# A change to a kernel

A Trainium2 kernel in raw Bass for eight cores. Each change is traced through the code before it is run; then its result is given, and at the end why.

## The inputs

From the reference program:

~~~python
kernel_name = 'mk_seq_postln_d1_jaxref_1024_255f34'
def setup_inputs(seed: int = 0):
    np.random.seed(seed)
    _w = jnp.asarray
    def _L0_attn_setup():
        import jax, jax.numpy as jnp
        import numpy as np
        D_MODEL = 1024
        N_HEADS = 16
        D_HEAD = D_MODEL // N_HEADS
        BLOCK = 128
        B, T = (2, 2048)
        def _flash_attention(Q, K, V, block_size, scale):
            Bb, H, Tt, d = Q.shape
            n_blocks = Tt // block_size
            Kb = K.reshape(Bb, H, n_blocks, block_size, d).transpose(2, 0, 1, 3, 4)
            Vb = V.reshape(Bb, H, n_blocks, block_size, d).transpose(2, 0, 1, 3, 4)
            starts = jnp.arange(n_blocks) * block_size
            q_pos = jnp.arange(Tt)
            def step(carry, xs):
                m, l, acc = carry
                kb, vb, st = xs
                scores = scale * jnp.einsum('bhtd,bhsd->bhts', Q, kb)
                kv_pos = st + jnp.arange(block_size)
                future = kv_pos[None, :] > q_pos[:, None]
                scores = jnp.where(future[None, None], -jnp.inf, scores)
                m_new = jnp.maximum(m, jnp.max(scores, axis=-1, keepdims=True))
                p = jnp.exp(scores - m_new)
                corr = jnp.exp(m - m_new)
                l = corr * l + jnp.sum(p, axis=-1, keepdims=True)
                acc = corr * acc + jnp.einsum('bhts,bhsd->bhtd', p, vb)
                return ((m_new, l, acc), None)
            m0 = jnp.full((Bb, H, Tt, 1), -jnp.inf, dtype=jnp.float32)
            l0 = jnp.zeros((Bb, H, Tt, 1), dtype=jnp.float32)
            a0 = jnp.zeros((Bb, H, Tt, d), dtype=jnp.float32)
            (m, l, acc), _ = jax.lax.scan(step, (m0, l0, a0), (Kb, Vb, starts))
            return acc / jnp.maximum(l, 1e-12)
        key = jax.random.key(seed)
        ks = jax.random.split(key, 5)
        x = jax.random.normal(ks[0], (B, T, D_MODEL), dtype=jnp.float32)
        def init_w(k):
            return jax.random.normal(k, (D_MODEL, D_MODEL), dtype=jnp.float32) / np.sqrt(D_MODEL).astype(np.float32)
        return {'x': x, 'Wq': init_w(ks[1]), 'Wk': init_w(ks[2]), 'Wv': init_w(ks[3]), 'Wo': init_w(ks[4])}
    _L0_attn_in = _L0_attn_setup()
    def _L0_ffn_setup():
        import jax, jax.numpy as jnp
        import numpy as np
        DIM = 1024
        HIDDEN = 3072
        SCALE = 1.0 / 127.0
        def _dequant(w_int, dtype):
            return w_int.astype(dtype) * jnp.asarray(SCALE, dtype)
        key = jax.random.key(seed)
        k_x, k_g, k_u, k_d = jax.random.split(key, 4)
        x = jax.random.normal(k_x, (4, 2048, DIM), dtype=jnp.float32)
        w_gate = jax.random.randint(k_g, (HIDDEN, DIM), -127, 128, dtype=jnp.int32)
        w_up = jax.random.randint(k_u, (HIDDEN, DIM), -127, 128, dtype=jnp.int32)
        w_down = jax.random.randint(k_d, (DIM, HIDDEN), -127, 128, dtype=jnp.int32)
        return {'x': x, 'w_gate': w_gate, 'w_up': w_up, 'w_down': w_down}
    _L0_ffn_in = _L0_ffn_setup()
    _d = {
        "L0_attn_x": _L0_attn_in["x"],
        "L0_attn_Wq": _L0_attn_in["Wq"],
        "L0_attn_Wk": _L0_attn_in["Wk"],
        "L0_attn_Wv": _L0_attn_in["Wv"],
        "L0_attn_Wo": _L0_attn_in["Wo"],
        "L0_ffn_w_gate": _L0_ffn_in["w_gate"],
        "L0_ffn_w_up": _L0_ffn_in["w_up"],
        "L0_ffn_w_down": _L0_ffn_in["w_down"],
    }
    _x0 = _d["L0_attn_x"]
    _d["L0_attn_x"] = jax.random.normal(jax.random.fold_in(jax.random.key(seed), 1), (4, 4096, 1024), dtype=_x0.dtype)
    del _x0
    return _d
~~~

## The kernel

This version passes the check below. Parts that the changes do not touch are left out, as marked.

~~~python
import numpy as np
import ml_dtypes
from contextlib import ExitStack
import concourse.bass as bass
import concourse.mybir as mybir
from concourse.bass_utils import run_bass_kernel_spmd
F32 = mybir.dt.float32
BF16 = mybir.dt.bfloat16
I32 = mybir.dt.int32
AF = mybir.ActivationFunctionType
AX = mybir.AxisListType
ALU = mybir.AluOpType
SBUF_BASE = 16512
FULL_CFG = dict(D=1024, NH=16, DH=64, HID=3072, T=4096, B=4,
                SCALE=0.125, QSCALE=1.0 / 127.0, EPS=1e-5)
# ... lines 16 to 33 left out
    def inc(self, instr, k=1):
        instr.then_inc(self.h, k)
        self.n += k
        return self.n
def wait(engine, sem, value):
    if value > 0:
        engine.wait_ge(sem.h, value)
def bank_steps(g):
    steps = []
    for kb in range(8 * g):
# ... lines 44 to 47 left out
    for base, m in ((own, 0), (oth, 1)):
        steps.append(([(base + 1, 128, 384, 0), (base + 3, 384, 128, 384)], (m, 384)))
    steps.append(([(own + 2, 256, 256, 0), (oth + 2, 256, 256, 256)], (2, 256)))
    return steps
def build_program(cfg):
    D, NH, HID, T = cfg["D"], cfg["NH"], cfg["HID"], cfg["T"]
    NCH = D // 128
    NHC = HID // 128
    TOWN = T // 2
    NTS = T // 512
    NBANK = TOWN // 512
    NPASS = NH // 2
    NTT = TOWN // 128
# ... lines 61 to 63 left out
    QS = cfg["QSCALE"]
    VW = 4 * 65
    EPS = float(cfg["EPS"])
    nc = bass.Bass("TRN2", target_bir_lowering=False, num_devices=1)
    pe, dve, act, pool, sp_q = nc.tensor, nc.vector, nc.scalar, nc.gpsimd, nc.sync
    xP = nc.dram_tensor("xP", [NTS, 128, NCH * 512], F32, kind="ExternalInput").ap()
    xtok = nc.dram_tensor("xtok", [TOWN, D], F32, kind="ExternalInput").ap()
    wqP = nc.dram_tensor("wqP", [NPASS, 128, NCH * 128], F32, kind="ExternalInput").ap()
    wkP = nc.dram_tensor("wkP", [NPASS, 128, NCH * 128], F32, kind="ExternalInput").ap()
    wvP = nc.dram_tensor("wvP", [NPASS // 2, 128, NCH * 256], F32, kind="ExternalInput").ap()
    woP = nc.dram_tensor("woP", [128, NCH * D], F32, kind="ExternalInput").ap()
    wguP = nc.dram_tensor("wguP", [NHC, 128, 2 * D], I32, kind="ExternalInput").ap()
    wdP = nc.dram_tensor("wdP", [128, NHC * D], I32, kind="ExternalInput").ap()
# ... lines 77 to 79 left out
    yout = nc.dram_tensor("yout", [TOWN, D], F32, kind="ExternalOutput").ap()
    linvd = nc.dram_tensor("linvd", [NPASS * NBANK, 1024], F32, kind="Internal").ap()
    wgub = nc.dram_tensor("wgub", [NHC, 128, 2 * D], BF16, kind="Internal").ap()
    wdb = nc.dram_tensor("wdb", [128, NHC * D], BF16, kind="Internal").ap()
    KB = 1024
    st = ExitStack()
    with st:
# ... lines 87 to 100 left out
        xb = [at_a(f"xb{i}", [128, NCH * 512], BF16) for i in range(NTS)]
        at_a = region(A0)
        x1 = [at_a(f"x1_{t}", [128, D], F32) for t in range(NTT)]
        at_b = region(B0)
        ofm = at_b("ofm", [128, NCH * TOWN], BF16)
        wkq = [at_b(f"wkq{i}", [128, NCH * 128], BF16) for i in range(4)]
        wkb, wqb = [wkq[2], wkq[0]], [wkq[3], wkq[1]]
        wvb = [at_b(f"wvb{i}", [128, NCH * 256], BF16) for i in range(2)]
        at_b = region(B0 + 32 * KB)
        wob = at_b("wob", [128, NCH * D], BF16)
        at_b = region(B0)
        wd = at_b("wd", [128, NHC * D], BF16)
        at_c = region(C0)
        kbuf = [at_c(f"kbuf{i}", [128, T], BF16) for i in range(2)]
        qbuf = [at_c(f"qbuf{i}", [128, TOWN], BF16) for i in range(2)]
        vbuf = [at_c(f"vbuf{i}", [128, 32 * VW], BF16) for i in range(2)]
        at_c = region(C0)
        ybf = [at_c(f"ybf{i}", [128, D], BF16) for i in range(3)]
# ... lines 119 to 124 left out
        wgu = [at_c(f"wgu{i}", [128, 2 * D], BF16) for i in range(NWB)]
# ... lines 126 to 147 left out
        s_pe = Sem(st, nc, "s_pe")
        s_dve = Sem(st, nc, "s_dve")
        s_act = Sem(st, nc, "s_act")
        s_ini = Sem(st, nc, "s_ini")
        s_xb = [Sem(st, nc, f"s_xb{i}") for i in range(NTS)]
        s_wk = [Sem(st, nc, f"s_wk{i}") for i in range(2)]
        s_wq = [Sem(st, nc, f"s_wq{i}") for i in range(2)]
        s_wv = [Sem(st, nc, f"s_wv{i}") for i in range(2)]
# ... lines 156 to 158 left out
        s_wo = Sem(st, nc, "s_wo")
        s_x1 = [Sem(st, nc, f"s_x1{i}") for i in range(4)]
# ... lines 161 to 170 left out
        for i in range(2):
            ones_at = vbuf[i][:, :].rearrange("p (k c) -> p k c", c=65)[:, :, 64:65]
# ... lines 173 to 175 left out
        wk_at, wq_at, wv_at = {}, {}, {}
        def load_wk(p):
            wk_at[p] = s_wk[p % 2].inc(pool.dma_start(wkb[p % 2][:, :], wkP[p]), 16)
        def load_wq(p):
            wq_at[p] = s_wq[p % 2].inc(pool.dma_start(wqb[p % 2][:, :], wqP[p]), 16)
        def load_wv(v):
            wv_at[v] = s_wv[v % 2].inc(pool.dma_start(wvb[v % 2][:, :], wvP[v]), 16)
        def load_x(ts):
            s_xb[ts].inc(pool.dma_start(xb[ts][:, :], xP[ts]), 16)
# ... lines 185 to 187 left out
        load_wv(0)
        for ts in range(1, NTS):
            load_x(ts)
        load_wk(1)
        load_wq(1)
        load_wv(1)
        att_ps = ExitStack()
        sps = [att_ps.enter_context(nc.psum_tensor(f"sps{i}", [128, 1024], F32))
               for i in range(2)]
        ops = att_ps.enter_context(nc.psum_tensor("ops", [65, 1024], F32))
        pp = [att_ps.enter_context(nc.psum_tensor(f"pp{i}", [128, 512], F32))
              for i in range(2)]
# ... lines 200 to 210 stand in the diff
            wait(pe, s_wk[p % 2], wk_at[p])
            wait(pe, s_xb[ts], 16)
            for c in range(NCH):
                mm = pe.matmul(pp[i][:, :], wkb[p % 2][:, c * 128:(c + 1) * 128],
                               xb[ts][:, c * 512:(c + 1) * 512],
                               start=(c == 0), stop=(c == NCH - 1))
                if c < NCH - 1:
                    yield 1.0
            s_pe.inc(mm)
            wait(dve, s_pe, s_pe.n)
            s_dve.inc(dve.tensor_copy(kbuf[p % 2][:, ts * 512:(ts + 1) * 512], pp[i][:, :]))
            pp_free[i] = s_dve.n
            k_ready[p] = s_dve.n
            yield 1.0
        def q_group(p, g):
            i = next_pp()
            wait(pe, s_dve, pp_free[i])
            wait(pe, s_wq[p % 2], wq_at[p])
            wait(pe, s_xb[2 * g], 16)
            for c in range(NCH):
                mm = pe.matmul(pp[i][:, :], wqb[p % 2][:, c * 128:(c + 1) * 128],
                               xb[2 * g][:, c * 512:(c + 1) * 512],
                               start=(c == 0), stop=(c == NCH - 1))
                if c < NCH - 1:
                    yield 1.0
            s_pe.inc(mm)
            wait(dve, s_pe, s_pe.n)
            s_dve.inc(dve.tensor_scalar_mul(qbuf[p % 2][:, g * 512:(g + 1) * 512],
                                            pp[i][:, :], cfg["SCALE"]))
            pp_free[i] = s_dve.n
            q_ready[p] = s_dve.n
            yield 1.0
        def v_group(v, ts, half):
            i = next_pp()
            wait(pe, s_dve, pp_free[i])
            wait(pe, s_wv[v % 2], wv_at[v])
            wait(pe, s_xb[ts], 16)
            for b in range(2):
                t0 = (2 * half + b) * 128
                for c in range(NCH):
                    mm = pe.matmul(pp[i][:, b * 256:(b + 1) * 256],
                                   xb[ts][:, c * 512 + t0:c * 512 + t0 + 128],
                                   wvb[v % 2][:, c * 256:(c + 1) * 256],
                                   start=(c == 0), stop=(c == NCH - 1))
                    if b == 0 or c < NCH - 1:
                        yield 0.52
            s_pe.inc(mm)
            wait(dve, s_pe, s_pe.n)
            kb = ts * 4 + half * 2
            dst = vbuf[v % 2][:, kb * VW:(kb + 2) * VW].rearrange(
                "p (k c) -> p k c", c=65)[:, :, 0:64]
            src = pp[i][:, :].rearrange("p (k c) -> p k c", c=64)
            s_dve.inc(dve.tensor_copy(dst, src))
# ... lines 264 to 337 stand in the diff
        act_c = [0]
        e8_free = [0]
        def squares(p, part):
            src = (kbuf[p % 2][:, 0:2048], kbuf[p % 2][:, 2048:4096], qbuf[p % 2][:, :])[part]
            wait(dve, s_dve, max(k_ready[p], q_ready.get(p, 0)))
            wait(dve, s_pe, sq_free[0])
            for h in range(2):
                s_dve.inc(dve.tensor_mul(sq[:, h * 1024:(h + 1) * 1024],
                                         src[:, h * 1024:(h + 1) * 1024],
                                         src[:, h * 1024:(h + 1) * 1024]))
            sq_at[0] = s_dve.n
        def norms(p, part):
            i = next_pp()
            wait(pe, s_dve, max(pp_free[i], sq_at[0], preset))
            for j in range(4):
                mm = pe.matmul(pp[i][32 * j:32 * j + 32, :], onesb[:, :],
                               sq[:, j * 512:(j + 1) * 512], start=True, stop=True)
            s_pe.inc(mm)
            sq_free[0] = s_pe.n
            wait(dve, s_pe, s_pe.n)
            s_dve.inc(dve.reduce_max(red[:, part:part + 1], pp[i][:, :], axis=AX.X))
            pp_free[i] = s_dve.n
            nrm_at[part] = s_dve.n
# ... lines 361 to 369 left out
        def gather_max(p):
            i = next_pp()
            wait(pe, s_dve, max(pp_free[i], sq_at[1]))
            e8_free[0] = s_pe.inc(pe.matmul(pp[i][:, 0:8], onesf[:, :], e8[:, :],
# ... lines 374 to 376 left out
            s_dve.inc(dve.reduce_max(kq[:, 0:2], pp[i][:, 0:8].rearrange(
                "p (a b) -> p a b", a=2), axis=AX.X))
            pp_free[i] = s_dve.n
            sq_at[1] = s_dve.n
        def roots(p):
# ... lines 382 to 386 left out
            c_ready[p] = s_dve.inc(dve.scalar_tensor_tensor(
                cbias[p % 2][:, 0:1], kq[:, 0:1], -1.0, kq[:, 1:2],
                op0=ALU.mult, op1=ALU.mult))
        pending = []
        tick = [0]
        pieces = [(wgub[n], wguP[n]) for n in range(NHC)]
        pieces += [(wdb[:, n * 2 * D:(n + 1) * 2 * D], wdP[:, n * 2 * D:(n + 1) * 2 * D])
                   for n in range(NHC // 2)]
        def convert_piece():
            if pieces:
                to, of = pieces.pop(0)
                wait(pool, s_pe, s_pe.n)
                s_cv.inc(pool.dma_start(to, of), 16)
        def wo_load(n):
            s_wo.inc(pool.dma_start(wob[:, n * D:(n + 1) * D], woP[:, n * D:(n + 1) * D]), 16)
        def x1_load(t, x_done):
            wait(pool, s_pe, x_done)
            s_x1[t // 4].inc(pool.dma_start(x1[t][:, :], xtok[t * 128:(t + 1) * 128, :]), 16)
        def x_done(tiles):
            for k, t in enumerate(range(2 * tiles[0], 2 * tiles[-1] + 2)):
                pending.append((tick[0] + 1 + 3 * k, lambda t=t, n=s_pe.n: x1_load(t, n)))
# ... lines 408 to 457 stand in the diff
            if ts % 2 == 0:
                for _ in q_group(0, ts // 2):
                    pass
            if ts < NTS - 1:
                for h in range(2):
                    for _ in v_group(0, ts, h):
                        pass
            if ts == NTS // 2:
                squares(0, 0)
            if ts == NTS // 2 + 1:
                norms(0, 0)
# ... lines 469 to 479 stand in the diff
        norms(0, 1)
        squares(0, 2)
        for _ in v_group(0, NTS - 1, 1):
# ... lines 483 to 489 stand in the diff
        for p in range(NPASS):
            for g in range(NBANK):
                bs = bank_steps(g)
                for n, (segs, mask) in enumerate(bs):
                    plan.append(dict(p=p, g=g, unit=p * NBANK + g, segs=segs, mask=mask,
                                     first=(n == 0), last=(n == len(bs) - 1),
                                     opens=(g == 0 and n == 0)))
        exp_at = {}
        pt_at = {}
        pv_at = {}
        evac_at = [0]
        wo_ready = {}
        def scores(j):
            s = plan[j]
            p, g = s["p"], s["g"]
            buf = sps[j % 2]
            kt, qt = kbuf[p % 2], qbuf[p % 2]
            if j >= 2:
                wait(pe, s_act, exp_at[j - 2])
            if s["opens"]:
                wait(pe, s_dve, max(k_ready[p], q_ready[p]))
            for kb, q0, w, so in s["segs"]:
                for h in range(2):
                    r = slice(64 * h, 64 * h + 64)
                    mm = pe.matmul(buf[:, h * 512 + so:h * 512 + so + w],
                                   kt[r, kb * 128:kb * 128 + 128],
                                   qt[r, g * 512 + q0:g * 512 + q0 + w],
                                   start=True, stop=True)
            s_pe.inc(mm)
            wait(act, s_pe, s_pe.n)
            if s["opens"]:
                wait(act, s_dve, c_ready[p])
# ... lines 522 to 524 left out
        def masks(j):
            s = plan[j]
            if s["mask"] is None:
                return
            kind, stride = s["mask"]
            wait(dve, s_act, exp_at[j])
            if j == 0:
                wait(dve, s_ini, s_ini.n)
            t = pt[j % NPT][:, :]
            m = mk[:, kind * 512:(kind + 1) * 512]
            if stride == 1:
                tv = t.rearrange("p (h q) -> p h q", h=2)[:, :, 0:128]
                mv_ = m[:, 0:256].rearrange("p (h q) -> p h q", h=2)
            else:
                tv = t.rearrange("p (h b q) -> p h b q", h=2, q=128)[:, :, 0:4:stride // 128, :]
                mv_ = m.rearrange("p (h b q) -> p h b q", h=2, q=128)
            s_dve.inc(dve.tensor_mul(tv, tv, mv_))
            pt_at[j] = (s_dve, s_dve.n)
        def values(j, half_turn, turn_of_heads):
            s = plan[j]
            p = s["p"]
            vt = vbuf[(p // 2) % 2]
            if half_turn == 0:
                wait(pe, pt_at[j][0], pt_at[j][1])
# ... lines 549 to 554 stand in the diff
                    h = half ^ turn_of_heads
                    r = slice(64 * half, 64 * half + 64)
                    c0 = kb * VW + (2 * (p % 2) + h) * 65
                    mm = pe.matmul(ops[:, h * 512 + q0:h * 512 + q0 + w],
                                   vt[r, c0:c0 + 65],
                                   pt[j % NPT][r, h * 512 + so:h * 512 + so + w],
                                   start=(s["first"] and half_turn == 0),
                                   stop=(s["last"] and half_turn == 1),
                                   skip_group_check=True)
            pv_at[j] = s_pe.inc(mm)
# ... lines 565 to 587 left out
        def unit_scale(u):
            k = 0
            p, g = u // NBANK, u % NBANK
            o = ostg[u % NOS]
            wait(dve, s_lb[k], s_lb[k].n)
            for h in range(2):
                s_dve.inc(dve.tensor_mul(
                    ofm[64 * h:64 * h + 64, p * TOWN + g * 512:p * TOWN + g * 512 + 512],
# ... lines 596 to 598 left out
            wo_ready[u] = s_dve.n
        def moments(t, h, ready):
            xv = x1[t][:, h * 512:(h + 1) * 512]
            wait(dve, s_dve, ready)
            s_dve.inc(dve.bn_stats(st6[t % 2][:, 6 * h:6 * h + 6], xv))
        def mean_var(t):
            m = mv[t]
            wait(dve, s_dve, s_dve.n)
            s_dve.inc(dve.bn_aggr(m[:, 0:2], st6[t % 2][:, :]))
            wait(dve, s_dve, s_dve.n)
            return s_dve.inc(dve.tensor_scalar_mul(m[:, 4:5], m[:, 0:1], -1.0))
        ybf_free = [0] * 3
        ybf_at, x1T_at, ln_ready = {}, {}, {}
        early_next = [0]
        over = [False]
        def rstd_early(t):
            m = mv[t]
            wait(act, s_dve, ln_ready[t])
            s_act.inc(act.activation(m[:, 5:6], m[:, 1:2], AF.Ln, bias=epsc[:, 0:1]))
            wait(act, s_act, s_act.n)
            ln_ready[t] = s_act.inc(act.activation(m[:, 2:3], m[:, 5:6], AF.Exp, scale=-0.5))
        def ybf_early(t):
            m = mv[t]
            wait(dve, s_act, ln_ready[t])
            s_dve.inc(dve.tensor_mul(m[:, 3:4], m[:, 4:5], m[:, 2:3]))
            wait(dve, s_dve, s_dve.n)
            wait(dve, s_pe, ybf_free[t % 3])
# ... lines 626 to 663 stand in the diff
            wait(pe, ybf_at[t][0], ybf_at[t][1])
            wait(pe, s_dve, pp_free[i])
            tp = pp[i][:, :].bitcast(BF16)
            for c in range(NCH):
                mm = pe.transpose(tp[:, c * 128:(c + 1) * 128],
                                  ybf[t % 3][:, c * 128:(c + 1) * 128], ident[:, :])
            ybf_free[t % 3] = s_pe.inc(mm)
            wait(dve, s_pe, s_pe.n)
            dst = x1T[g][:, :].rearrange("p (c q) -> p c q", c=NCH)[:, :, k * 128:(k + 1) * 128]
            n = s_dve.inc(dve.tensor_copy(dst, tp.rearrange("p (c q) -> p c q", c=NCH)))
            x1T_at[g] = (s_dve, n)
            pp_free[i] = n
            yield LAST
        def early_tiles():
            while early_next[0] < 8 and not over[0]:
                t = early_next[0]
                if (NPASS - 1) * NBANK + t // 4 not in wo_ready:
# ... lines 681 to 704 stand in the diff
            if done["last"]:
                u = done["unit"]
                unit_out(u, j)
                late = (6, 13) if done["g"] == NBANK - 1 else (8, 18)
                pending.append((tick[0] + late[0], lambda u=u: unit_recip(u)))
                pending.append((tick[0] + late[1], lambda u=u: unit_scale(u)))
                pending.sort(key=lambda e: e[0])
            if done["p"] < NPASS - 1 and j % 13 == 12:
                convert_piece()
            n = j - (NJ - 136)
            if 0 <= n < 48 and n % 8 == 2:
                wait(pool, s_pe, s_pe.n)
                wo_load(2 + n // 8)
            if n in (68, 70):
                wait(pool, s_pe, s_pe.n)
                wo_load((n - 68) // 2)
        NJ = len(plan)
        periods = []
        for first in (j for j in range(NJ) if plan[j]["first"]):
            left = len(bank_steps(plan[first]["g"]))
            parts = -(-left // 3)
            j = first
            for n in range(parts):
                size = -(-left // (parts - n))
                periods.append(list(range(j, j + size)))
                j += size
                left -= size
        periods += [[], []]
        scores(0)
        scores(1)
        begun, fresh = [], []
        for n, now in enumerate(periods):
            heads = n % 2
            tick[0] = now[-1] if now else NJ
# ... lines 739 to 779 stand in the diff
        att_act = s_act.n
        att_dve = s_dve.n
        att_ps.close()
        dps = [[st.enter_context(nc.psum_tensor(f"dps{i}_{h}", [128, 512], F32))
                for h in range(2)] for i in range(2)]
        ups = [st.enter_context(nc.psum_tensor(f"ups{i}", [128, 512], F32)) for i in range(2)]
        gps = st.enter_context(nc.psum_tensor("gps", [128, 512], F32))
        tps = st.enter_context(nc.psum_tensor("tps", [128, 1024], BF16))
        dps_free = [[(s_act, att_act)] * 2, [(s_act, att_act)] * 2]
# ... lines 789 to 798 left out
        def out_proj(t):
            g, i = t // 4, t % 2
            if t % 4 == 0:
                wait(pe, s_dve, max(wo_ready[p * NBANK + g] for p in range(NPASS)))
                if t == 0:
                    wait(pe, s_wo, s_wo.n)
            for h in range(2):
                wait(pe, dps_free[i][h][0], dps_free[i][h][1])
                for kc in range(NCH):
                    mm = pe.matmul(dps[i][h][:, :],
                                   ofm[:, kc * TOWN + t * 128:kc * TOWN + t * 128 + 128],
                                   wob[:, kc * D + h * 512:kc * D + h * 512 + 512],
                                   start=(kc == 0), stop=(kc == NCH - 1))
                s_pe.inc(mm)
                wait(dve, s_pe, s_pe.n)
                if h == 0:
                    wait(dve, s_x1[t // 4], s_x1[t // 4].n)
                xv = x1[t][:, h * 512:(h + 1) * 512]
                s_dve.inc(dve.tensor_add(xv, dps[i][h][:, :], xv))
                dps_free[i][h] = (s_dve, s_dve.n)
                moments(t, h, s_dve.n)
            ln_ready[t] = mean_var(t)
        def normalised(t):
            rstd_shift(t, ln_ready[t])
            wait(act, s_pe, ybf_free[t % 3])
            n = s_act.inc(act.activation(ybf[t % 3][:, :], x1[t][:, :], AF.Identity,
                                         bias=mv[t][:, 3:4], scale=mv[t][:, 2:3]))
            ybf_at[t] = (s_act, n)
        def turn(t):
            g, k = t // 4, t % 4
            wait(pe, ybf_at[t][0], ybf_at[t][1])
            wait(pe, tps_free[0][0], tps_free[0][1])
            for c in range(NCH):
                mm = pe.transpose(tps[:, c * 128:(c + 1) * 128],
                                  ybf[t % 3][:, c * 128:(c + 1) * 128], ident[:, :])
            ybf_free[t % 3] = s_pe.inc(mm)
            wait(act, s_pe, s_pe.n)
            dst = x1T[g][:, :].rearrange("p (c q) -> p c q", c=NCH)[:, :, k * 128:(k + 1) * 128]
            src = tps[:, :].rearrange("p (c q) -> p c q", c=NCH)
            x1T_at[g] = (s_act, s_act.inc(act.copy(dst, src)))
# ... lines 839 to 842 left out
        def load_wgu():
            n = wgu_next[0]
            if n >= NBANK * NHC:
# ... lines 846 to 851 left out
        def load_wd():
            n = wd_next[0]
            if n < 6:
                s_wd[n].inc(pool.dma_start(wd[:, n * 4 * D:(n + 1) * 4 * D],
                                           wdb[:, n * 4 * D:(n + 1) * 4 * D]), 16)
                wd_next[0] += 1
        wait(pool, s_cv, s_cv.n)
        for _ in range(NWB):
            load_wgu()
        first_late = early_next[0]
        turned = max(first_late - 1, 0)
        for t in range(first_late, NTT):
            if t == first_late + 1:
                settle(NJ + 6)
            if t == NTT - 4:
                settle(NJ + 100)
            out_proj(t)
            while turned <= t - 2:
# ... lines 870 to 879 left out
        def gate_up(g):
            xt = x1T[g]
            wait(pe, x1T_at[g][0], x1T_at[g][1])
            for hc in range(NHC):
# ... lines 884 to 888 left out
                if n == 0:
                    wait(pe, s_dve, max(pp_free))
                for c in range(NCH):
                    mm = pe.matmul(gps[:, :], wgu[i][:, c * 128:(c + 1) * 128],
                                   xt[:, c * 512:(c + 1) * 512],
                                   start=(c == 0), stop=(c == NCH - 1))
                g_done = s_pe.inc(mm)
                wait(pe, s_dve, ups_free[j])
                for c in range(NCH):
                    mm = pe.matmul(ups[j][:, :], wgu[i][:, D + c * 128:D + (c + 1) * 128],
                                   xt[:, c * 512:(c + 1) * 512],
                                   start=(c == 0), stop=(c == NCH - 1))
                wgu_free[i] = s_pe.inc(mm)
# ... lines 902 to 915 left out
        def finish_tile(t):
            rstd_shift(t, ln2_ready[t])
            if t == NTT - 1:
                both = s_act.n
                s_act.inc(act.activation(x1[t][:, 0:512], x1[t][:, 0:512], AF.Identity,
                                         bias=mv[t][:, 3:4], scale=mv[t][:, 2:3]))
                wait(sp_q, s_act, s_act.n)
                s_out.inc(sp_q.dma_start(yout[t * 128:(t + 1) * 128, 0:512],
                                         x1[t][:, 0:512]), 16)
                wait(dve, s_act, both)
                s_dve.inc(dve.tensor_scalar(x1[t][:, 512:D], x1[t][:, 512:D], mv[t][:, 2:3],
                                            mv[t][:, 3:4], ALU.mult, ALU.add))
                wait(sp_q, s_dve, s_dve.n)
                s_out.inc(sp_q.dma_start(yout[t * 128:(t + 1) * 128, 512:D],
# ... lines 930 to 935 left out
        def down(g):
            preload_table_set(nc, "natural_log_exp_and_others")
            for k in range(4):
                t = 4 * g + k
                i = t % 2
                for h in range(2):
                    wait(pe, dps_free[i][h][0], dps_free[i][h][1])
                    for hc in range(NHC):
# ... lines 944 to 947 left out
                        mm = pe.matmul(dps[i][h][:, :],
# ... lines 949 to 953 left out
                    xv = x1[t][:, h * 512:(h + 1) * 512]
                    wait(dve, ybf_at[t][0], ybf_at[t][1])
# ... lines 956 to 974 left out
def make_core_inputs(cfg, x, wq, wk, wv, wo, wg, wu, wd):
    bf = ml_dtypes.bfloat16
    tril = np.triu(np.ones((128, 128), np.float32))
    D, HID, T = cfg["D"], cfg["HID"], cfg["T"]
# ... lines 979 to 997 left out
    for c in range(2 * cfg["B"]):
        b, H = c // 2, c % 2
        cols = np.concatenate([np.arange(g * 128, (g + 1) * 128) for g in _own_blocks(cfg, H)])
# ... lines 1001 to 1011 left out
def assemble_output(cfg, results):
    T, D, B = cfg["T"], cfg["D"], cfg["B"]
    out = np.empty((B, T, D), np.float32)
    for c, r in enumerate(results):
        b, H = c // 2, c % 2
        cols = np.concatenate([np.arange(g * 128, (g + 1) * 128) for g in _own_blocks(cfg, H)])
        out[b, cols, :] = np.asarray(r["yout"])
    return out
def kernel(L0_attn_x, L0_attn_Wq, L0_attn_Wk, L0_attn_Wv, L0_attn_Wo,
           L0_ffn_w_gate, L0_ffn_w_up, L0_ffn_w_down):
    cfg = FULL_CFG
# ... lines 1023 to 1031 left out
    return assemble_output(cfg, res.results)
~~~

## The check

Each version is built for the chip and then run in the instruction-level simulator with its race detector on. The run must end, and the outputs must be finite and agree with the reference within bounds. A version can fail by a data race, a semaphore race, a deadlock, NaN or inf, wrong values, a read of memory that it has not written, or a refusal by the build. The simulator fills memory that was never written with NaN and refuses most reads of bytes that still belong to an earlier tile.

## Change 1, to the kernel above

~~~diff
--- before.py
+++ after.py
@@ -200,11 +200,14 @@
         PIECE, LAST, WAITS = 1, 2, 3
         pp_free = [0, 0]
         pp_turn = [0]
+        opened = [None]
         def next_pp():
-            i = pp_turn[0] % 2
+            if opened[0] is not None:
+                return 1 - opened[0]["bank"]
             pp_turn[0] += 1
-            return i
+            return pp_turn[0] % 2
         k_ready, q_ready, v_ready, c_ready = {}, {}, {}, {}
+        v_done = {0: 2 * NTS}
         def k_group(p, ts):
             i = next_pp()
             wait(pe, s_dve, pp_free[i])
@@ -264,74 +267,72 @@
             pp_free[i] = s_dve.n
             v_ready[v] = s_dve.n
             yield 0.52
-        def halves(outs, lhs, rhs, turns, first, last):
-            for half in range(2):
-                n = half ^ turns
-                r = slice(64 * half, 64 * half + 64)
-                mm = pe.matmul(outs[n], lhs[n][r, :], rhs[n][r, :], start=first, stop=last,
-                               skip_group_check=True)
-            return mm
-        def kq_pair(w, w_sem, w_value, tiles, evacuate):
-            for i in range(2):
+        def turn_on(new):
+            old = opened[0]
+            if new is not None:
+                i = next_pp()
                 wait(pe, s_dve, pp_free[i])
-                wait(pe, s_xb[tiles[i]], 16)
-            wait(pe, w_sem, w_value)
-            for turns in range(2):
-                if turns == 1:
-                    wait(pe, s_pe, flipped)
-                for c in range(NCH):
-                    wc = w[:, c * 128:(c + 1) * 128]
-                    mm = halves([pp[0][:, :], pp[1][:, :]], [wc, wc],
-                                [xb[t][:, c * 512:(c + 1) * 512] for t in tiles],
-                                turns, turns == 0 and c == 0, turns == 1 and c == NCH - 1)
+                for sem, value in new["waits"]:
+                    wait(pe, sem, value)
+                new["bank"] = i
+            if old is not None:
+                wait(pe, s_pe, old["began"])
+            for c in range(NCH):
+                for group, r in ((new, slice(0, 64)), (old, slice(64, 128))):
+                    if group is None:
+                        continue
+                    mms = group["mms"]
+                    each = len(mms) // NCH
+                    for n in range(c * each, (c + 1) * each):
+                        cols, lhs, rhs = mms[n]
+                        mm = pe.matmul(pp[group["bank"]][:, cols], lhs[r, :], rhs[r, :],
+                                       start=(group is new and n == 0),
+                                       stop=(group is old and n == len(mms) - 1),
+                                       skip_group_check=True)
                     if c == NCH - 1:
-                        flipped = s_pe.inc(mm)
-                        if turns == 1:
-                            for i in range(2):
-                                wait(dve, s_pe, flipped)
-                                pp_free[i] = evacuate(i)
-                    if c % 4 == 3:
-                        yield PIECE
-        def k_pair(p, ts):
-            def evacuate(i):
+                        group["began"] = s_pe.inc(mm)
+                if c == NCH - 1 and old is not None:
+                    wait(dve, s_pe, old["began"])
+                    pp_free[old["bank"]] = old["finish"](pp[old["bank"]])
+                if c == NCH - 1:
+                    opened[0] = new
+                if c % 4 == 3:
+                    yield PIECE
+        def k_begin(p, ts):
+            def finish(bank):
                 k_ready[p] = s_dve.inc(dve.tensor_copy(
-                    kbuf[p % 2][:, (ts + i) * 512:(ts + i + 1) * 512], pp[i][:, :]))
+                    kbuf[p % 2][:, ts * 512:(ts + 1) * 512], bank[:, :]))
                 return s_dve.n
-            return kq_pair(wkb[p % 2], s_wk[p % 2], wk_at[p], (ts, ts + 1), evacuate)
-        def q_pair(p, g):
-            def evacuate(i):
+            w = wkb[p % 2]
+            mms = [(slice(0, 512), w[:, c * 128:(c + 1) * 128],
+                    xb[ts][:, c * 512:(c + 1) * 512]) for c in range(NCH)]
+            return turn_on(dict(mms=mms, finish=finish,
+                                waits=[(s_xb[ts], 16), (s_wk[p % 2], wk_at[p])]))
+        def q_begin(p, g):
+            def finish(bank):
                 q_ready[p] = s_dve.inc(dve.tensor_scalar_mul(
-                    qbuf[p % 2][:, (g + i) * 512:(g + i + 1) * 512], pp[i][:, :], cfg["SCALE"]))
+                    qbuf[p % 2][:, g * 512:(g + 1) * 512], bank[:, :], cfg["SCALE"]))
                 return s_dve.n
-            return kq_pair(wqb[p % 2], s_wq[p % 2], wq_at[p], (2 * g, 2 * g + 2), evacuate)
-        def v_quad(v, ts):
-            for i in range(2):
-                wait(pe, s_dve, pp_free[i])
-            wait(pe, s_xb[ts], 16)
-            wait(pe, s_wv[v % 2], wv_at[v])
-            for turns in range(2):
-                if turns == 1:
-                    wait(pe, s_pe, flipped)
-                for b in range(2):
-                    for c in range(NCH):
-                        wc = wvb[v % 2][:, c * 256:(c + 1) * 256]
-                        t0 = [c * 512 + (2 * i + b) * 128 for i in range(2)]
-                        mm = halves([pp[i][:, b * 256:(b + 1) * 256] for i in range(2)],
-                                    [xb[ts][:, t:t + 128] for t in t0], [wc, wc], turns,
-                                    turns == 0 and b == 0 and c == 0,
-                                    turns == 1 and c == NCH - 1)
-                    if b == 1:
-                        flipped = s_pe.inc(mm)
-                        if turns == 1:
-                            for i in range(2):
-                                wait(dve, s_pe, flipped)
-                                kb = ts * 4 + i * 2
-                                dst = vbuf[v % 2][:, kb * VW:(kb + 2) * VW].rearrange(
-                                    "p (k c) -> p k c", c=65)[:, :, 0:64]
-                                src = pp[i][:, :].rearrange("p (k c) -> p k c", c=64)
-                                pp_free[i] = s_dve.inc(dve.tensor_copy(dst, src))
-                            v_ready[v] = s_dve.n
-                    yield PIECE
+            w = wqb[p % 2]
+            mms = [(slice(0, 512), w[:, c * 128:(c + 1) * 128],
+                    xb[2 * g][:, c * 512:(c + 1) * 512]) for c in range(NCH)]
+            return turn_on(dict(mms=mms, finish=finish,
+                                waits=[(s_xb[2 * g], 16), (s_wq[p % 2], wq_at[p])]))
+        def v_begin(v, ts, half):
+            def finish(bank):
+                kb = ts * 4 + half * 2
+                dst = vbuf[v % 2][:, kb * VW:(kb + 2) * VW].rearrange(
+                    "p (k c) -> p k c", c=65)[:, :, 0:64]
+                src = bank[:, :].rearrange("p (k c) -> p k c", c=64)
+                v_ready[v] = s_dve.inc(dve.tensor_copy(dst, src))
+                v_done[v] = v_done.get(v, 0) + 1
+                return s_dve.n
+            mms = [(slice(b * 256, b * 256 + 256),
+                    xb[ts][:, c * 512 + (2 * half + b) * 128:c * 512 + (2 * half + b) * 128 + 128],
+                    wvb[v % 2][:, c * 256:(c + 1) * 256])
+                   for b in range(2) for c in range(NCH)]
+            return turn_on(dict(mms=mms, finish=finish,
+                                waits=[(s_xb[ts], 16), (s_wv[v % 2], wv_at[v])]))
         sq_free = [0]
         sq_at = [0, 0]
         nrm_at = [0, 0, 0]
@@ -408,50 +409,61 @@
             pending.sort(key=lambda e: e[0])
         def filler(p):
             n = p + 1
-            if n >= NPASS:
-                return
             v = (p + 2) // 2
-            tiles = []
+            groups = []
             if 2 * v < NPASS:
                 lo = 0 if p % 2 == 0 else NTS // 2
-                tiles = list(range(lo, lo + NTS // 2))
-            def some_values():
-                if tiles:
-                    yield from v_quad(v, tiles.pop(0))
-            yield from k_pair(n, 0)
-            yield from k_pair(n, 2)
+                groups = [(v, ts, h) for ts in range(lo, lo + NTS // 2) for h in range(2)]
+            def some_values(count):
+                for _ in range(count):
+                    if groups:
+                        yield from v_begin(*groups.pop(0))
+            yield from k_begin(n, 0)
+            if p % 2 == 0 and 0 < p and v < NPASS // 2:
+                wait(pool, s_pe, s_pe.n)
+                load_wv(v)
+            for ts in (1, 2, 3):
+                yield from k_begin(n, ts)
+            yield from q_begin(n, 0)
             squares(n, 0)
-            yield from q_pair(n, 0)
+            yield from q_begin(n, 1)
+            norms(n, 0)
+            yield LAST
+            yield from k_begin(n, 4)
             if n == NPASS - 1:
                 x_done(range(0, 4))
-            norms(n, 0)
+            for ts in (5, 6, 7):
+                yield from k_begin(n, ts)
+            yield from q_begin(n, 2)
+            squares(n, 1)
+            yield from q_begin(n, 3)
+            norms(n, 1)
             yield LAST
-            yield from k_pair(n, 4)
-            yield from k_pair(n, 6)
-            squares(n, 1)
-            yield from q_pair(n, 2)
+            if groups:
+                yield from some_values(1)
+            else:
+                yield from turn_on(None)
+            squares(n, 2)
             if n == NPASS - 1:
                 x_done(range(4, 8))
             if n + 2 < NPASS:
                 wait(pool, s_pe, s_pe.n)
                 load_wk(n + 2)
                 load_wq(n + 2)
-            norms(n, 1)
-            squares(n, 2)
-            yield LAST
-            yield from some_values()
+            yield from some_values(2)
             norms(n, 2)
             spread(n)
             yield LAST
-            yield from some_values()
+            yield from some_values(1)
             gather_max(n)
             yield LAST
-            yield from some_values()
+            yield from some_values(1)
             roots(n)
-            yield from some_values()
-            if p % 2 == 1 and v + 1 < NPASS // 2:
-                wait(pool, s_pe, s_pe.n)
-                load_wv(v + 1)
+            yield from some_values(3)
+        def fillers():
+            for p in range(NPASS - 1):
+                yield from filler(p)
+            yield from early_tiles()
         for ts in range(NTS):
             for _ in k_group(0, ts):
                 pass
@@ -469,11 +481,12 @@
         wait(pool, s_pe, s_pe.n)
         load_wk(2)
         load_wq(2)
-        work = filler(0)
+        work = fillers()
         def fill(pieces_now):
             for _ in range(pieces_now):
                 if next(work, None) != PIECE:
-                    return
+                    return False
+            return True
         squares(0, 1)
         for _ in v_group(0, NTS - 1, 0):
             pass
@@ -483,7 +496,7 @@
             pass
         norms(0, 2)
         spread(0)
-        fill(4)
+        fill(2)
         gather_max(0)
         roots(0)
         plan = []
@@ -549,6 +562,8 @@
                 if s["first"]:
                     wait(pe, s_dve, evac_at[0])
                 if s["opens"]:
+                    while v_done[p // 2] < 2 * NTS:
+                        next(work)
                     wait(pe, s_dve, v_ready[p // 2])
             for kb, q0, w, so in s["segs"]:
                 for half in range(2):
@@ -626,38 +641,27 @@
             n = s_dve.inc(dve.tensor_scalar(ybf[t % 3][:, :], x1[t][:, :], m[:, 2:3], m[:, 3:4],
                                             ALU.mult, ALU.add))
             ybf_at[t] = (s_dve, n)
-        def early_tile(t):
+        def early_half(t, h):
             g = t // 4
-            for i in range(2):
-                wait(pe, s_dve, pp_free[i])
-            if t % 4 == 0:
-                wait(pe, s_dve, max(wo_ready[p * NBANK + g] for p in range(NPASS)))
-                wait(pe, s_wo, s_wo.n)
-            for turns in range(2):
-                if turns == 1:
-                    wait(pe, s_pe, flipped)
-                for kc in range(NCH):
-                    ot = ofm[:, kc * TOWN + t * 128:kc * TOWN + t * 128 + 128]
-                    mm = halves([pp[0][:, :], pp[1][:, :]], [ot, ot],
-                                [wob[:, kc * D + h * 512:kc * D + h * 512 + 512]
-                                 for h in range(2)],
-                                turns, turns == 0 and kc == 0, turns == 1 and kc == NCH - 1)
-                    if kc == NCH - 1:
-                        flipped = s_pe.inc(mm)
-                        if turns == 1:
-                            wait(dve, s_pe, flipped)
-                            wait(dve, s_x1[g], 64)
-                            for h in range(2):
-                                xv = x1[t][:, h * 512:(h + 1) * 512]
-                                pp_free[h] = s_dve.inc(dve.tensor_add(xv, pp[h][:, :], xv))
-                            for h in range(2):
-                                moments(t, h, pp_free[h])
-                    if kc % 4 == 3:
-                        yield PIECE
-            ln_ready[t] = mean_var(t)
-            pending.append((tick[0] + 3, lambda: rstd_early(t)))
-            pending.append((tick[0] + 5, lambda: ybf_early(t)))
-            pending.sort(key=lambda e: e[0])
+            def finish(bank):
+                if h == 0:
+                    wait(dve, s_x1[g], 64)
+                xv = x1[t][:, h * 512:(h + 1) * 512]
+                free = s_dve.inc(dve.tensor_add(xv, bank[:, :], xv))
+                moments(t, h, free)
+                if h == 1:
+                    ln_ready[t] = mean_var(t)
+                    pending.append((tick[0] + 3, lambda: rstd_early(t)))
+                    pending.append((tick[0] + 5, lambda: ybf_early(t)))
+                    pending.sort(key=lambda e: e[0])
+                return free
+            waits = []
+            if t % 4 == 0 and h == 0:
+                waits = [(s_dve, max(wo_ready[p * NBANK + g] for p in range(NPASS))),
+                         (s_wo, s_wo.n)]
+            mms = [(slice(0, 512), ofm[:, kc * TOWN + t * 128:kc * TOWN + t * 128 + 128],
+                    wob[:, kc * D + h * 512:kc * D + h * 512 + 512]) for kc in range(NCH)]
+            return turn_on(dict(mms=mms, finish=finish, waits=waits))
         def early_turn(t):
             g, k = t // 4, t % 4
             i = next_pp()
@@ -681,24 +685,25 @@
                     yield WAITS
                     continue
                 early_next[0] += 1
-                yield from early_tile(t)
-                if t > 0:
-                    while t - 1 not in ybf_at:
-                        yield WAITS
-                    yield from early_turn(t - 1)
+                yield from early_half(t, 0)
+                yield from early_half(t, 1)
+                if t > 1:
+                    yield from turned_early(t - 2)
+            yield from turn_on(None)
+            if early_next[0] > 1:
+                yield from turned_early(early_next[0] - 2)
+        def turned_early(t):
+            while t not in ybf_at:
+                yield WAITS
+            yield from early_turn(t)
         def settle(now):
             while pending and pending[0][0] <= now:
                 pending.pop(0)[1]()
         def look_ahead(j):
-            nonlocal work
             if j >= NJ:
                 return
-            s = plan[j]
-            if s["opens"] and j > 0:
-                for _ in work:
-                    pass
-                p = s["p"]
-                work = filler(p) if p < NPASS - 1 else early_tiles()
+            while plan[j]["p"] not in c_ready:
+                next(work)
             scores(j)
         def finished(j):
             done = plan[j]
@@ -739,41 +744,47 @@
             new_bank = bool(fresh) and plan[fresh[0]]["first"] and fresh[0] > 0
             if begun:
                 wait(pe, s_pe, pv_at[begun[-1]])
-            for j in begun[:1]:
-                values(j, 1, heads)
-                finished(j)
-            for j in now[:1]:
-                look_ahead(j + 2)
-                masks(j)
-            for j in begun[1:]:
-                values(j, 1, heads)
-                finished(j)
-            if not new_bank:
-                for j in fresh[:1]:
+            pieces_now = 2
+            if now and plan[now[0]]["p"] == NPASS - 2 and not new_bank and n % 8 != 4:
+                pieces_now = 1
+            def seconds(steps):
+                for j in steps:
+                    values(j, 1, heads)
+                    finished(j)
+            def firsts(steps):
+                for j in steps:
                     values(j, 0, heads)
-            for j in now[1:2]:
-                look_ahead(j + 2)
-                masks(j)
-            if not new_bank:
-                for j in fresh[1:]:
-                    values(j, 0, heads)
-                for j in now[2:]:
+            def following(steps):
+                for j in steps:
                     look_ahead(j + 2)
                     masks(j)
-            settle(tick[0])
-            fill(1 if now and plan[now[0]]["p"] == NPASS - 2 and not new_bank else 2)
             if new_bank:
-                for j in fresh[:1]:
-                    values(j, 0, heads)
-                for j in now[2:]:
-                    look_ahead(j + 2)
-                    masks(j)
-                for j in fresh[1:]:
-                    values(j, 0, heads)
+                seconds(begun)
+                following(now[:1])
+                settle(tick[0])
+                more = fill(1)
+                following(now[1:2])
+                if more and pieces_now > 1:
+                    fill(1)
+                firsts(fresh[:1])
+                following(now[2:])
+                firsts(fresh[1:])
+            else:
+                seconds(begun[:2])
+                following(now[:1])
+                seconds(begun[2:])
+                firsts(fresh[:2])
+                following(now[1:-1])
+                firsts(fresh[2:])
+                settle(tick[0])
+                more = fill(1)
+                following(now[1:][-1:])
+                if more and pieces_now > 1:
+                    fill(1)
             begun, fresh = fresh, now
         over[0] = True
-        for cost in work:
-            if cost == WAITS:
+        for got in work:
+            if got == WAITS:
                 settle(NJ + 5)
         settle(NJ + 5)
         att_pe = s_pe.n
~~~

### Trace

1. Hunks in order.
- `next_pp`: takes the bank opposite `opened[0]["bank"]`, else alternates; adds `v_done`.
- `halves`, `kq_pair` and `v_quad` give way to `turn_on`, `k_begin`, `q_begin`, `v_begin`. PSUM `pp[0..1]`, rows 0:64 for the new group and 64:128 for the old.
- `filler`: single groups; `load_wv(v)` moves near the start of even passes; `x_done`, `load_wk` and `load_wq` move.
- `fillers()` is one generator; `fill` returns a bool; the prologue has `fill(2)`.
- `values` may pull `next(work)` until `v_done` is 16.
- `early_half` replaces `early_tile`; turning lags two tiles.
- `look_ahead` pulls work only until `c_ready` exists.
- The period loop has a new order of `values`, `scores`, `masks`, `settle`, `fill`.

2. Bank ownership. Turn A: group A writes its bank i with rows 0:64 after `wait(pe, s_dve, pp_free[i])`. At c=7, `group["began"] = s_pe.inc(mm)` and `opened[0] = new`. Turn B: B takes bank 1-i, and PE does `wait(pe, s_pe, old["began"])` before rows 64:128 go into bank i. Two row tiles in flight in one bank would be a collision by the Trainium skill's PSUM page; that wait separates them. At c=7 the old group's `began` is overwritten by its second increment, DVE waits for that value, and `pp_free` is set from `finish`. Turn C writes bank i only after `pp_free[i]`. Closed.

3. Can `norms`, `gather_max` or `early_turn` land in the half-finished bank? They run between turns, when `opened[0]` is the half-finished group, so they get the other bank, evacuated under `pp_free`. After `turn_on(None)` both banks are evacuated. In the prologue, `fill(2)` takes the yields at c=3 and c=7; `opened[0]` is set before the second, so `gather_max(0)` avoids that bank.

4. Written bits. For K and Q, `start` is set at n=0 of the new half only. For V there are 16 matmuls, two per c: n=0 starts, clearing the whole 2 KiB bank's bits; n=8 is the first at columns 256:512 and finds them clear, so it overwrites. The old half adds. No `start` enters that bank in between, by step 3. Only n=15 carries `stop`, so columns 0:256 never see one; the PSUM page gives `last_mm` no effect, and `skip_group_check=True` stands. Closed.

5. Does one continuous generator run ahead into `kbuf[(p+1)%2]`, which pass p-1 still reads? The old code started filler p only when pass p opened; nothing guards that now, so the pace must be counted. Line 44 is left out, but NJ-136 marks two passes, so 68 steps each: 5, 13, 21, 29. Periods of three give 2+5+7+10 = 24 per pass.
A filler with V has 12+8 = 20 turns, hence 40 PIECE, and 4 LAST. The PIECE runs are 12, 12, 6, 2, 8, all even. The head start of 2 keeps pairs aligned, so every LAST comes first in its period, `more` is False, and it costs the whole period. 20+4 = 24 periods: no drift.

6. Position therefore stays one period ahead. In the last period of pass p-1, filler p does K0's first half, which writes only PSUM. The first write of `kbuf[(p+1)%2]` comes in K1's turn, in the first period of pass p (in pass 6, the second). All scores of p-1 are emitted by then, since `look_ahead(j + 2)` leads, and DVE waits on a later `s_pe` value. `qbuf` follows later still. Closed by the count.

7. `v_done`: the 8th V group of filler p-1 finishes in K0's turn of filler p, in the last period of pass p-1. `values` opens in the second period of pass p, so 16 is reached (8+8 over two fillers) and the loop is idle. `vbuf[v % 2]` is first rewritten in the second V turn, long after the values of p-1. `c_ready` is set by `roots` on resume 39, period 21, before the opening scores in period 24.

8. Inputs of `squares`. K3 finishes in Q0's turn, and `squares(n, 0)` follows Q0. K7 finishes in Q2's turn, and `squares(n, 1)` follows. Q3 finishes in V1's turn or `turn_on(None)`, and `squares(n, 2)` follows. Each `norms` comes before the next `squares`, with `sq_free` waited on.

9. Overlays and reloads. `x_done(range(0, 4))` comes after `k_begin(7, 4)`, which closes Q1, the last reader of `xb[2]`; the old group's increment is last, so `s_pe.n` covers it. `x_done(range(4, 8))` comes after `turn_on(None)`, which closes Q3 on `xb[6]`. Filler 6 has no V groups. `load_wk(n + 2)` and `load_wq(n + 2)` come after Q3 closes. `load_wv(2)` and `load_wv(3)` overwrite weights of V groups 0 and 1, closed already (V 1's last in filler 2). `wob` pieces 2 to 7 are loaded at finished steps 410 to 450, after filler 6's K0 turn, and pieces 0 and 1 at 476 and 478, after Q of pass 7 closed.

10. Pass 6: `pieces_now` is 2 in seven of 24 periods. The filler is 26 PIECE and 4 LAST. If `roots(7)` is late, `look_ahead` pulls it; if early, `early_tiles` yields WAITS. No StopIteration before `c_ready`.

11. Period order. Every `seconds` and `firsts` stands no later relative to each `look_ahead` than before, so whatever the left-out lines 522 to 524 take from `pv_at` is no older. `following` covers `now` once: for three steps 0, 1, 2; for two 0, then 1. The last `values` emitted in a period is `fresh[-1]`, so the opening `wait(pe, s_pe, pv_at[begun[-1]])` separates the flipped row tiles in `ops`. `new_bank` calls `seconds(begun)`, hence `unit_out`, before `firsts`.

12. Early tiles. Half (t,1) finishes in (t+1,0), which then queues `ybf_early(t)`. Slot `t % 3` needs t-3 turned: that happens in iteration t-1, so `ybf_free` is current. After the loop `turn_on(None)` finishes the last half, tile `early_next-2` is turned, and `turned = first_late - 1` takes the last one. During draining the `rstd_early` and `ybf_early` entries lie at most at NJ+5, which `settle(NJ + 5)` runs, so WAITS ends. `s_x1[g]` at 64: four loads emitted much earlier. `mean_var` runs only after both moments.

13. Deadlock: the printed new waits use values already emitted, so emission order satisfies them.

14. The riskiest access is the write of `kbuf` by a filler no longer tied to its pass; the pace of exactly 24 periods, with `more` ending a period at LAST, closes it. The half-finished bank is closed by `return 1 - opened[0]["bank"]`. No fault was found; the forecast is a pass, with the left-out lines as residual risk.

Verdict before the run: it passes the check (chance of passing: 85 in 100).

### Result

The version passed the check. It also gave the right result on a Trainium2 chip.

## Why change 1 passed

A near version failed with a data race:

~~~text
RaceCondition: Single-core race (core 0)
WRITE(wvb1_73) without proper synchronization with prior op WRITE(wvb1_73) that updates s_wv1 to 16, but this WRITE only waited on s_wv1 >= 0. Both are SDMA packets (numbered per (queue, engine) ring, over the whole run, in the order their producers registered them): prior is packets on SWDGE queue 0 (qPoolDynamic) engines 0,1,2,3,4,5,6,7,8,9,10,11,12,13,14,15 (#13 on engine 0); current is packets on SWDGE queue 0 (qPoolDynamic) engines 0,1,2,3,4,5,6,7,8,9,10,11,12,13,14,15 (#16 on engine 0): same ring (engine 0), but no packet from #13 up to (not including) #16 carries DMB or WB, and a bit on [cut]
[cut]
~~~

From that version to this one:

~~~diff
--- before.py
+++ after.py
@@ -420,5 +420,5 @@
                         yield from v_begin(*groups.pop(0))
             yield from k_begin(n, 0)
-            if p % 2 == 0 and 0 < v < NPASS // 2:
+            if p % 2 == 0 and 0 < p and v < NPASS // 2:
                 wait(pool, s_pe, s_pe.n)
                 load_wv(v)
~~~

The weak spot is a reload of a V-weight buffer. The prologue already issues `load_wv(1)` into `wvb[1]`. In filler 0, `v = (p + 2) // 2` is 1, so the near version's `0 < v < NPASS // 2` holds and `load_wv(1)` is issued a second time. Its only guard is `wait(pool, s_pe, s_pe.n)`. PE has not waited on `s_wv[1]` by then, because the first V group of v=1 comes later in filler 0. The `s_pe` value therefore says nothing about the first load. The message names this pair: two writes of `wvb1_73`, the first taking `s_wv1` to 16, the second having waited only for 0. The DMA page of the Trainium skill decides it: DMAs on one queue or engine are not ordered, and only the completion semaphore shows that data has landed.

With `0 < p` the only reloads are `load_wv(2)` at p=2 and `load_wv(3)` at p=4. Before each, PE passed `(s_wv[v % 2], wv_at[v])`, or `wait(pe, s_wv[v % 2], wv_at[v])` in `v_group`, for the earlier load of that buffer. The matmuls behind that wait increment `s_pe`, and Pool waits for that count, so both the earlier write and its reads are ordered before the reload.

The trace in hindsight. The forecast was right. Step 9 decided the point that the near version breaks: it lists only `load_wv(2)` and `load_wv(3)` and shows the earlier readers closed. It argues from the readers and never says that their wait on `s_wv` also orders the earlier write, nor why p=0 must be skipped, so that risk is closed only in part. The 24-period pace of steps 5 to 7 recounts correctly, but it rests on the left-out lines of `bank_steps`, with 68 steps inferred from `NJ - 136`. The pass agrees with that inference, and with the bank ownership of steps 2 to 4, in the simulator and in the chip's right result.

To carry over. When a buffer's load moves inside a loop of passes, list which loads each pass issues, the prologue's included, and check for each reload that it is ordered after the previous load of that buffer, by a wait for that load itself or for a semaphore count that an engine raises behind its own wait for that load, and after the buffer's reads too.
